# A change to a kernel

A Trainium2 kernel in Tile for eight cores. Each change is traced through the code before it is run; then its result is given, and at the end why.

## The inputs

From the reference program:

~~~python
kernel_name = 'mk_adaln_d1_jaxref_r8_e971c3'
~~~

The reference program's inputs, by name, type and shape, before any split over the cores:

~~~text
L0_attn_x: bfloat16 [1, 2048, 256]
L0_attn_w_qa: bfloat16 [256, 96]
L0_attn_q_a_norm_w: bfloat16 [96]
L0_attn_w_qb: bfloat16 [96, 3072]
L0_attn_w_kva: bfloat16 [256, 128]
L0_attn_kv_a_norm_w: bfloat16 [64]
L0_attn_w_kvb: bfloat16 [64, 4096]
L0_attn_w_o: bfloat16 [2048, 256]
L0_ffn_w_gate: bfloat16 [256, 8]
L0_ffn_wi_0: bfloat16 [8, 256, 128]
L0_ffn_wi_1: bfloat16 [8, 256, 128]
L0_ffn_wo: bfloat16 [8, 128, 256]
L0_c: bfloat16 [1, 256]
L0_wmod: bfloat16 [256, 1536]
~~~

## The kernel

This version passes the check below.

~~~python
from itertools import islice
import numpy as np
import ml_dtypes
import concourse.bass as bass
from concourse import mybir
BF = mybir.dt.bfloat16
F32 = mybir.dt.float32
ALU = mybir.AluOpType
ACTF = mybir.ActivationFunctionType
GROUPS = [list(range(8))]
S, D, H, NB = 2048, 256, 16, 16
QL, KL, DN, DR = 96, 64, 128, 64
SCALE = 1.0 / np.sqrt(192.0)
def input_shard_spec():
    ax = ("core_a", "core_b", "hbm")
    return {
        "L0_attn_w_qb": (None, ax),
        "L0_attn_w_kvb": (None, ax),
        "L0_attn_w_o": (ax, None),
    }
def _tables():
    inv = (1.0 / (10000.0 ** (np.arange(0, DR, 2, dtype=np.float32) / DR))).astype(np.float32)
    fr = np.outer(np.arange(S, dtype=np.float32), inv)
    emb = np.concatenate((fr, fr), -1)
    cos, sin = np.cos(emb), np.sin(emb)
    tok = np.concatenate((cos, sin), -1).reshape(2, 8, 8, 16, 128)
    tok = tok.transpose(2, 1, 3, 0, 4).reshape(8, 128, 2, 128)
    tra = np.stack((cos.T, sin.T), 1).reshape(DR, 2, 4, 512).transpose(2, 0, 1, 3)
    tra = np.concatenate((tra, tra), 1)
    con = np.zeros((128, 11, 128), np.float32)
    con[:, 0] = np.eye(128)
    con[:, 1] = np.triu(np.ones((128, 128)))
    con[:, 2] = -1e30 * np.tril(np.ones((128, 128)), -1)
    for e in range(8):
        con[e, 3 + e, :] = 1.0
    b = ml_dtypes.bfloat16
    return tok.astype(b), tra.astype(b), con.astype(b)
def kernel(tc, ins, outs):
    nc = tc.nc
    out = outs[0][0]
    x = ins["L0_attn_x"][0]
    tok_np, tra_np, con_np = _tables()
    tok_d = nc.inline_tensor(tok_np, name="tok_tab")
    tra_d = nc.inline_tensor(tra_np, name="tra_tab")
    con_d = nc.inline_tensor(con_np, name="con_tab")
    with tc.sbuf_pool(name="w", bufs=1) as wp, tc.sbuf_pool(name="a", bufs=2) as ap_, \
            tc.psum_pool(name="ps", bufs=1) as pp:
        def wt(shape, dt=BF, name=None):
            return wp.tile(shape, dt, name=name)
        def mm_ps(shape, dt=F32):
            return pp.tile(shape, dt, name="mm", tag="mm", bufs=2)
        pid = nc.sync.partition_id()
        xv = x.rearrange("(b r p) d -> r b p d", r=8, p=16)
        idt = wt([128, 3, 128], name="idt")
        esel = wt([128, 8, 128], name="esel")
        xt = [wt([128, D], name=f"xt{j}") for j in range(2)]
        cs = wt([128, 2, 128], name="cs")
        cT = wt([128, 2], name="cT")
        wmA = wt([128, 2, 512], name="wmA")
        wmB = wt([128, 2, 1024], name="wmB")
        wcat = wt([128, 2, 288], name="wcat")
        wqb = wt([QL, 384], name="wqb")
        wkvb = wt([KL, 512], name="wkvb")
        wo_a = wt([128, 2, 256], name="wo_a")
        wqn_b = wt([QL, 1], name="wqn_b")
        wkn_b = wt([KL, 1], name="wkn_b")
        wqn = wt([QL, 1], F32, name="wqn")
        wkn = wt([128, 1], F32, name="wkn")
        tra = [wt([128, 2, 512], name=f"tra{j}") for j in range(4)]
        wg = wt([128, 2, 8], name="wg")
        wi0 = [wt([128, 8, 128], name=f"wi0{k}") for k in range(2)]
        wi1 = [wt([128, 8, 128], name=f"wi1{k}") for k in range(2)]
        wo = wt([128, 8, 256], name="wo")
        wm = ins["L0_wmod"][:, :].rearrange("(k p) n -> p k n", p=128)
        nc.scalar.dma_start(out=cT[:], in_=ins["L0_c"][0].rearrange("(k p) -> p k", p=128))
        nc.scalar.dma_start(out=wmA[:], in_=wm[:, :, 0:512])
        nc.sync.dma_start(out=xt[0][:], in_=xv[bass.ds(pid, 1), 0:8])
        nc.sync.dma_start(out=idt[:], in_=con_d[:, 0:3, :])
        nc.sync.dma_start(out=wcat[:, :, 96:224], in_=ins["L0_attn_w_kva"][:, :].rearrange("(k p) n -> p k n", p=128))
        nc.sync.dma_start(out=wcat[:, :, 0:96], in_=ins["L0_attn_w_qa"][:, :].rearrange("(k p) n -> p k n", p=128))
        nc.sync.dma_start(out=xt[1][:], in_=xv[bass.ds(pid, 1), 8:16])
        nc.sync.dma_start(out=cs[:], in_=tok_d[bass.ds(pid, 1)].rearrange("o p j d -> (o p) j d"))
        nc.gpsimd.dma_start(out=wqn_b[:], in_=ins["L0_attn_q_a_norm_w"][:].rearrange("(p o) -> p o", o=1))
        nc.gpsimd.dma_start(out=wkn_b[:], in_=ins["L0_attn_kv_a_norm_w"][:].rearrange("(p o) -> p o", o=1))
        nc.sync.dma_start(out=wqb[:], in_=ins["L0_attn_w_qb"][:, :])
        nc.sync.dma_start(out=wkvb[:], in_=ins["L0_attn_w_kvb"][:, :])
        nc.sync.dma_start(out=tra[0][:], in_=tra_d[0])
        nc.sync.dma_start(out=tra[1][:], in_=tra_d[1])
        nc.sync.dma_start(out=wmB[:], in_=wm[:, :, 512:1536])
        nc.sync.dma_start(out=wo_a[:], in_=ins["L0_attn_w_o"][:, :].rearrange("(h p) n -> p h n", p=128))
        def after(dma, dep):
            tc.add_manual_dep(dma.ins, dep.ins.name,
                              mybir.DependencyInfo(mybir.DependencyClass.Sync, mybir.DependencyReason.DATA),
                              reason="bulk load after the gather's operands")
        bulk = [
            (tra[2][:], tra_d[2]),
            (wo[:], ins["L0_ffn_wo"][:, :, :].rearrange("e p n -> p e n")),
            (tra[3][:], tra_d[3]),
            (wg[:], ins["L0_ffn_w_gate"][:, :].rearrange("(k p) n -> p k n", p=128)),
            (wi0[0][:], ins["L0_ffn_wi_0"][:, 0:128, :].rearrange("e p m -> p e m")),
            (wi0[1][:], ins["L0_ffn_wi_0"][:, 128:256, :].rearrange("e p m -> p e m")),
            (wi1[0][:], ins["L0_ffn_wi_1"][:, 0:128, :].rearrange("e p m -> p e m")),
            (wi1[1][:], ins["L0_ffn_wi_1"][:, 128:256, :].rearrange("e p m -> p e m")),
            (esel[:], con_d[:, 3:11, :]),
        ]
        def load_after(dep):
            if bulk:
                dst, src = bulk.pop(0)
                after(nc.sync.dma_start(out=dst, in_=src), dep)
        ident = idt[:, 0]
        tri = idt[:, 1]
        nhalf = wt([128, 2], F32, name="nhalf")
        nc.gpsimd.memset(nhalf[:], -0.5)
        th = wt([128, 2], F32, name="th")
        sc2 = wt([128, 2], F32, name="sc2")
        sc = wt([128, 2], name="sc")
        def silu_c():
            nc.scalar.activation(out=th[:], in_=cT[:], func=ACTF.Tanh, scale=0.5)
            nc.vector.scalar_tensor_tensor(out=sc2[:], in0=th[:], scalar=1.0, in1=cT[:], op0=ALU.add, op1=ALU.mult)
            nc.vector.tensor_scalar(out=sc[:], in0=sc2[:], scalar1=0.5, scalar2=None, op0=ALU.mult)
        mod = wt([128, 8], F32, name="mod")
        def modcols(wm_, col0, dst):
            ps = mm_ps([128, 4])
            for m in range(4):
                for k in range(2):
                    nc.tensor.matmul(ps[:, m:m + 1], wm_[:, k, col0 + 128 * m:col0 + 128 * m + 128], sc[:, k:k + 1],
                                     start=(k == 0), stop=(k == 1))
            nc.vector.tensor_copy(out=mod[:, dst:dst + 2], in_=ps[:, 0:2])
            nc.vector.tensor_scalar(out=mod[:, dst + 2:dst + 4], in0=ps[:, 2:4], scalar1=1.0, scalar2=None, op0=ALU.add)
        def rot_cols(dst, src, n):
            d = dst.rearrange("p k (i two) -> p k i two", two=2)
            s = src.rearrange("p k (i two) -> p k i two", two=2)
            nc.gpsimd.tensor_scalar(out=d[:, :, :, 0], in0=s[:, :, :, 1], scalar1=-1.0, scalar2=0.0, op0=ALU.mult, op1=ALU.add)
            nc.gpsimd.tensor_copy(out=d[:, :, :, 1], in_=s[:, :, :, 0])
        def ln_stats(src, sl, tag):
            st = ap_.tile([128, 6], F32, name="st" + tag)
            nc.vector.bn_stats(out=st[sl], in_=src[sl])
            mv = ap_.tile([128, 2], F32, name="mv" + tag)
            nc.vector.bn_aggr(out=mv[sl], in_=st[sl])
            rs = ap_.tile([128, 1], F32, name="rs" + tag)
            nc.gpsimd.tensor_scalar(out=rs[sl], in0=mv[sl, 1:2], scalar1=1e-5, scalar2=None, op0=ALU.add)
            nc.gpsimd.tensor_tensor(out=rs[sl], in0=rs[sl], in1=nhalf[sl, 0:1], op=ALU.pow)
            return mv, rs
        def ln_apply(src, stats, mi, sl, hT, psum, tag, split, mid=None):
            mv, rs = stats
            xn = ap_.tile([128, 256], BF, name="xn" + tag)
            nc.vector.tensor_scalar(out=xn[sl], in0=src[sl], scalar1=mv[sl, 0:1], scalar2=rs[sl], op0=ALU.subtract, op1=ALU.mult)
            if mid:
                mid()
            for k in range(2):
                ps = psum([128, 128], BF)
                nc.tensor.transpose(ps[:, sl], xn[sl, 128 * k:128 * k + 128], idt[sl, 0, sl])
                if k and split:
                    nc.scalar.activation(out=hT[k][:, sl], in_=ps[:, sl], func=ACTF.Identity, scale=mod[:, mi + 3:mi + 4],
                                         bias=mod[:, mi + 1:mi + 2])
                else:
                    nc.vector.tensor_scalar(out=hT[k][:, sl], in0=ps[:, sl], scalar1=mod[:, mi + 2 + k:mi + 3 + k],
                                            scalar2=mod[:, mi + k:mi + k + 1], op0=ALU.mult, op1=ALU.add)
        kq = [wt([128, 8, 128], name=f"kq{i}") for i in range(4)]
        va = [wt([128, 8, 72], name=f"va{j}") for j in range(2)]
        wvo_all = wt([128, 8, 256], name="wvo_all")
        ya = [wt([128, n, 256], name=f"ya{n}{k}") for k, n in enumerate((8, 8))]
        o_in = [wt([128, 8, 128], name=f"oin{g}") for g in range(2)]
        mine = [wt([128, 2, 128], name=f"mine{j}") for j in range(2)]
        kt = [wt([128, 128], name=f"kt{j}") for j in range(2)]
        kT = [wt([128, 4, 8, 16], name=f"kT{i}") for i in range(4)]
        wn = wt([96, 128], name="wn")
        wc = wt([96, 2, 64], name="wc")
        wr = wt([96, 2, 64], name="wr")
        def big(shape, dt=F32):
            return pp.tile(shape, dt, name="s", tag="s", bufs=4)
        def warm(n, cols=512):
            ps = big([128, 512])
            for _ in range(n):
                nc.tensor.matmul(ps[:, 0:cols], ident, tra[0][:, 0, 0:cols], start=True, stop=True)
        def p1_a(j):
            return ln_stats(xt[j], slice(0, 128), "p")
        def p1_b(j, stats, mid=None):
            hT = [ap_.tile([128, 128], BF, name=f"hT{k}p") for k in range(2)]
            ln_apply(xt[j], stats, 0, slice(0, 128), hT, mm_ps, "p", True, mid)
            return hT
        def p1_c(j, hT):
            y = big([128, 288])
            for k in range(2):
                nc.tensor.matmul(y[:], hT[k][:], wcat[:, k], start=(k == 0), stop=(k == 1))
            ss = ap_.tile([128, 2], F32, name="ss")
            junk = ap_.tile([128, 96], F32, name="junk")
            nc.scalar.activation(out=junk[:], in_=y[:, 0:96], func=ACTF.Square, scale=float(96 ** -0.5), accum_out=ss[:, 0:1])
            nc.scalar.activation(out=junk[:, 0:64], in_=y[:, 96:160], func=ACTF.Square, scale=0.125, accum_out=ss[:, 1:2])
            return y, ss
        def p1_k(j, y):
            kr = ap_.tile([128, 128], F32, name="kr")
            nc.vector.tensor_tensor(out=kr[:], in0=y[:, 160:288], in1=cs[:, j], op=ALU.mult)
            nc.vector.tensor_tensor(out=kt[j][:, 64:128], in0=kr[:, 0:64], in1=kr[:, 64:128], op=ALU.add)
        def p1_r(ss):
            rr = ap_.tile([128, 2], F32, name="rr")
            nc.gpsimd.tensor_scalar(out=rr[:], in0=ss[:], scalar1=1e-6, scalar2=None, op0=ALU.add)
            nc.gpsimd.tensor_tensor(out=rr[:], in0=rr[:], in1=nhalf[:, 0:2], op=ALU.pow)
            return rr
        def p1_d(j, y, rr):
            qn = ap_.tile([128, 96], BF, name="qn")
            nc.vector.tensor_scalar(out=kt[j][:, 0:64], in0=y[:, 96:160], scalar1=rr[:, 1:2], scalar2=None, op0=ALU.mult)
            nc.scalar.activation(out=qn[:], in_=y[:, 0:96], func=ACTF.Copy, scale=rr[:, 0:1])
            return qn
        def p1_e(j, qn):
            psk, psq = big([128, 2, 64], BF), big([128, 2, 64], BF)
            nc.tensor.transpose(psk[:].rearrange("p c n -> p (c n)"), kt[j][:], ident)
            warm(1, 512 if j else 320)
            nc.tensor.transpose(psq[0:96].rearrange("p c n -> p (c n)"), qn[:], ident)
            nc.vector.tensor_scalar(out=mine[j][:, :, 0:64], in0=psk[:], scalar1=wkn[:], scalar2=None, op0=ALU.mult)
            nc.scalar.activation(out=mine[j][0:96, :, 64:128], in_=psq[0:96], func=ACTF.Copy, scale=wqn[:])
        cc, sems = None, []
        def send(dst, src, **pat):
            sem = sems.pop(0)
            inc = cc.remote_dma_broadcast_einops(dst, src, remote_sem=sem, **pat)
            cc.wait_inc(sem, inc, acquire=[dst])
        def gather_v(j):
            send(va[j][:, :, 0:64], kt[j][:, 0:64], repeat="R (b p) l -> S (R p) b l", sizes=dict(p=16))
        def gather_kq(j, m):
            send(kq[2 * j + m][:], mine[j][:, m], repeat="R p f -> S p R f")
        def kview(i):
            return kq[i][:, :, 0:64].rearrange("q r (b p) -> q b r p", p=16)
        def absorb_T():
            ps = mm_ps([128, 4, 128], BF)
            for h in range(2):
                nc.tensor.transpose(ps[:, h, 0:96], wqb[:, 192 * h:192 * h + 128], idt[0:96, 0, 0:96])
                nc.tensor.transpose(ps[:, 2 + h, 0:64], wkvb[:, 256 * h:256 * h + 128], idt[0:64, 0, 0:64])
                nc.tensor.transpose(ps[:, 2 + h, 64:128], wkvb[:, 256 * h + 128:256 * h + 256], idt[0:64, 0, 0:64])
            wT = wt([128, 4, 128], name="wT")
            nc.scalar.copy(out=wT[:, 0:2, 0:96], in_=ps[:, 0:2, 0:96])
            nc.scalar.copy(out=wT[:, 2:4], in_=ps[:, 2:4])
            return wT
        def absorb_mm():
            ps = mm_ps([128, 2, 64])
            for h in range(2):
                nc.tensor.matmul(ps[0:96, h], wT[:, h, 0:96], wT[:, 2 + h, 0:64], start=True, stop=True)
            nc.scalar.copy(out=wn[:], in_=ps[0:96].rearrange("p h n -> p (h n)"))
        wog = wt([128, 8, 256], name="wog")
        ga = wt([128, 256], F32, name="ga")
        gb = wt([128, 256], F32, name="gb")
        scb = wt([128, 2, 128], name="scb")
        wkn2 = wt([128, 1], F32, name="wkn2")
        wvo = wt([128, 256], name="wvo")
        def modrow(g, col0):
            ps = mm_ps([128, 256])
            for k in range(2):
                nc.tensor.matmul(ps[:], scb[:, k], wmB[:, k, col0:col0 + 256], start=(k == 0), stop=(k == 1))
            sg = ap_.tile([128, 256], F32, name="sg")
            mg = ap_.tile([128, 256], F32, name="mg")
            nc.vector.tensor_scalar(out=sg[:], in0=ps[:], scalar1=0.0, scalar2=0.5, op0=ALU.is_ge, op1=ALU.subtract)
            nc.vector.tensor_tensor(out=mg[:], in0=ps[:], in1=sg[:], op=ALU.mult)
            nc.vector.scalar_tensor_tensor(out=g[:], in0=mg[:], scalar=0.125, in1=sg[:], op0=ALU.max, op1=ALU.mult)
        def value_out():
            modrow(ga, 0)
            yield
            ps = mm_ps([128, 256])
            for h in range(2):
                nc.tensor.matmul(ps[64 * h:64 * h + 64], wT[:, 2 + h, 64:128], wo_a[:, h], start=True, stop=True)
            nc.vector.scalar_tensor_tensor(out=wvo[:], in0=ps[:], scalar=wkn2[:], in1=ga[:], op0=ALU.mult, op1=ALU.mult)
            send(wvo_all[:], wvo[:], repeat="R p f -> S p R f")
            yield
        def ffn_weights():
            modrow(gb, 768)
            modcols(wmB, 256, 4)
            yield
            for e in range(8):
                more.append(lambda e=e: nc.gpsimd.tensor_tensor(out=wog[:, e], in0=wo[:, e], in1=gb[:], op=ALU.mult))
        qts = {}
        rcs = wt([128, 4, 2, 4, 1], F32, name="rcs")
        def qproj(i):
            qa = kq[i][0:96, :, 64:128].rearrange("q r (b p) -> q b r p", p=16)
            qt = ap_.tile([128, 2, 512], BF, name="qt", bufs=4)
            qts[i] = qt
            psum = mm_ps if i else big
            t = []
            for k, w in enumerate((wc, wr)):
                ps = psum([128, 512])
                nc.tensor.matmul(ps[:], w[:].rearrange("p h n -> p (h n)"), qa, start=True, stop=True)
                if i == 0 and k == 1:
                    pe = ap_.tile([128, 512], BF, name="pe")
                    nc.scalar.copy(out=pe[:], in_=ps[:])
                    ps = pe
                t_ = ap_.tile([128, 512], BF, name=f"t{k}")
                nc.vector.tensor_tensor(out=t_[:], in0=ps[:], in1=tra[i][:, k], op=ALU.mult)
                t.append(t_)
            yield
            pn = psum([128, 512])
            nc.tensor.matmul(pn[:], wn[:], qa, start=True, stop=True)
            for h in range(2):
                if i < 2:
                    nc.scalar.copy(out=qt[0:64, h], in_=pn[64 * h:64 * h + 64])
                else:
                    nc.vector.tensor_copy(out=qt[0:64, h], in_=pn[64 * h:64 * h + 64])
                add = nc.gpsimd if i == 3 else nc.vector
                add.tensor_tensor(out=qt[64:128, h], in0=t[0][64 * h:64 * h + 64], in1=t[1][64 * h:64 * h + 64], op=ALU.add)
            yield
        okn = wt([1, 8], F32, name="okn")
        def count_safe():
            f = ap_.tile([128, 32], F32, name="f")
            r = rcs[:].rearrange("p i h s o -> p (i h s o)")
            nc.vector.tensor_scalar(out=f[:], in0=r, scalar1=float(np.exp(-60.0)), scalar2=None, op0=ALU.is_ge)
            f2 = ap_.tile([128, 32], F32, name="f2")
            cnt = ap_.tile([128, 1], F32, name="cnt")
            nc.vector.scalar_tensor_tensor(out=f2[:], in0=r, scalar=float(np.exp(50.0)), in1=f[:], op0=ALU.is_le,
                                           op1=ALU.mult, accum_out=cnt[:])
            cntb = ap_.tile([128, 1], BF, name="cntb")
            nc.vector.tensor_copy(out=cntb[:], in_=cnt[:])
            return cntb
        def share_safe(cntb):
            ps = mm_ps([1, 1])
            nc.tensor.matmul(ps[:], cntb[:], ones[:], start=True, stop=True)
            mine_ok = wt([1, 1], F32, name="mine_ok")
            nc.vector.tensor_copy(out=mine_ok[:], in_=ps[:])
            send(okn[:], mine_ok[:], repeat="R p f -> S p (R f)")
        def unsafe_flag():
            tot = ap_.tile([1, 1], F32, name="tot")
            nc.vector.reduce_sum(out=tot[:], in_=okn[:], axis=mybir.AxisListType.X)
            flag = wt([1, 1], mybir.dt.int32, name="flag")
            nc.vector.tensor_scalar(out=flag[:], in0=tot[:], scalar1=float(8 * 128 * 32), scalar2=None, op0=ALU.is_lt)
            return flag
        def exact(i):
            qt = qts[i]
            mx = ap_.tile([128, 8], F32, name="mx")
            for h in range(2):
                for sb in range(4):
                    part = ap_.tile([128, 4], F32, name="part")
                    for c in range(i + 1):
                        nk = 512 if c < i else 128 * sb + 128
                        ps = big([128, 512])
                        nc.tensor.matmul(ps[:, 0:nk], qt[:, h, 128 * sb:128 * sb + 128],
                                         kT[c][:].rearrange("q b r p -> q (b r p)")[:, 0:nk], start=True, stop=c < i)
                        if c == i:
                            nc.tensor.matmul(ps[:, 128 * sb:nk], idt[:, 2], ident, start=False, stop=True)
                        nc.vector.reduce_max(out=part[:, c:c + 1], in_=ps[:, 0:nk], axis=mybir.AxisListType.X)
                    nc.vector.reduce_max(out=mx[:, 4 * h + sb:4 * h + sb + 1], in_=part[:, 0:i + 1], axis=mybir.AxisListType.X)
            ng = ap_.tile([128, 8], BF, name="ng")
            nc.vector.tensor_scalar(out=ng[:], in0=mx[:], scalar1=-1.0, scalar2=None, op0=ALU.mult)
            ps = mm_ps([8, 128], BF)
            nc.tensor.transpose(ps[:], ng[:], ident)
            ngT = ap_.tile([8, 128], BF, name="ngT")
            nc.vector.tensor_copy(out=ngT[:], in_=ps[:])
            o = pp.tile([128, 2, 512], F32, name="o")
            ot = o[:, :, 0:260].rearrange("p h (s l) -> p h s l", l=65)
            for kb in range(4 * i + 4):
                j, b = divmod(kb, 8)
                r = max(0, kb - 4 * i)
                q0 = 128 * r
                kTb = kT[kb // 4][:, kb % 4].rearrange("q r p -> q (r p)")
                p = ap_.tile([128, 2, 512], BF, name="p", bufs=5)
                for h in range(2):
                    s = big([128, 512])
                    nc.tensor.matmul(s[:, q0:512], kTb, qt[:, h, q0:512], start=True, stop=False)
                    if kb >= 4 * i:
                        nc.tensor.matmul(s[:, q0:q0 + 128], ident, idt[:, 2], start=False, stop=False)
                    for sb in range(r, 4):
                        nc.tensor.matmul(s[:, 128 * sb:128 * sb + 128], esel[0:8, 4 * h + sb], ngT[:], start=False, stop=sb == 3)
                    nc.scalar.activation(out=p[:, h, q0:512], in_=s[:, q0:512], func=ACTF.Exp, scale=float(SCALE))
                for h in range(2):
                    for sb in range(r, 4):
                        nc.tensor.matmul(ot[:, h, sb], p[:, h, 128 * sb:128 * sb + 128], va[j][:, b, 0:65],
                                         start=(kb == 0 and sb == 0), stop=(kb == 4 * i + sb), skip_group_check=True)
            on = ap_.tile([128, 4, 128], BF, name="on")
            rc = rcs[:, i]
            nc.vector.reciprocal(out=rc, in_=ot[:, :, :, 64:65])
            nc.vector.tensor_tensor(out=on[:].rearrange("p s (h l) -> p h s l", h=2), in0=ot[:, :, :, 0:64],
                                    in1=rc.broadcast_to([128, 2, 4, 64]), op=ALU.mult)
            dst = o_in[i // 2][64 * (i % 2):64 * (i % 2) + 64]
            send(dst, on[:], rearrange="R (S p) b l -> S (b p) R l", sizes=dict(p=16))
        def attention():
            todo, o = [], {}
            orders = [[0, 1, 2, 3], [0, 4, 1, 5, 2, 6, 7, 3], [0, 1, 8, 2, 3, 9, 4, 5, 10, 6, 11, 7],
                      [0, 1, 2, 12, 3, 4, 5, 13, 6, 7, 8, 14, 9, 10, 15, 11]]
            def mask(i, kb, p):
                if i > 1 and kb >= 4 * i:
                    q0 = 128 * (kb - 4 * i)
                    nc.gpsimd.tensor_tensor(out=p[:, :, q0:q0 + 128], in0=p[:, :, q0:q0 + 128],
                                            in1=idt[:, 1:2].broadcast_to([128, 2, 128]), op=ALU.mult)
            def av(i, kb, p):
                j, b = divmod(kb, 8)
                if kb == 0:
                    o[0] = pp.tile([128, 2, 512], F32, name="o")
                    o[1] = ap_.tile([128, 4, 128], BF, name="on")
                ot = o[0][:, :, 0:260].rearrange("p h (s l) -> p h s l", l=65)
                last = kb == orders[i][-1]
                for h in range(2):
                    for sb in range(max(0, kb - 4 * i), 4):
                        nc.tensor.matmul(ot[:, h, sb], p[:, h, 128 * sb:128 * sb + 128], va[j][:, b, 0:65],
                                         start=(kb == 0 and sb == 0), stop=last or i == 0 and kb == sb, skip_group_check=True)
                if not last:
                    return
                on, rc = o[1], rcs[:, i]
                nc.vector.reciprocal(out=rc, in_=ot[:, :, :, 64:65])
                nc.vector.tensor_tensor(out=on[:].rearrange("p s (h l) -> p h s l", h=2), in0=ot[:, :, :, 0:64],
                                        in1=rc.broadcast_to([128, 2, 4, 64]), op=ALU.mult)
                dst = o_in[i // 2][64 * (i % 2):64 * (i % 2) + 64]
                send(dst, on[:], rearrange="R (S p) b l -> S (b p) R l", sizes=dict(p=16))
            for i in range(4):
                for t, kb in enumerate(orders[i]):
                    qt = qts[i]
                    q0 = 128 * max(0, kb - 4 * i)
                    kTb = kT[kb // 4][:, kb % 4].rearrange("q r p -> q (r p)")
                    neg = kb >= 4 * i and i < 2
                    p = ap_.tile([128, 2, 512], BF, name="p", bufs=5)
                    for h in range(2):
                        s = big([128, 512])
                        nc.tensor.matmul(s[:, q0:512], kTb, qt[:, h, q0:512], start=True, stop=not neg)
                        if neg:
                            nc.tensor.matmul(s[:, q0:q0 + 128], ident, idt[:, 2], start=False, stop=True)
                        load_after(nc.scalar.activation(out=p[:, h, q0:512], in_=s[:, q0:512], func=ACTF.Exp, scale=float(SCALE)))
                    if todo:
                        mask(*todo[-1])
                    todo.append((i, kb, p))
                    yield i, t
                    if len(todo) > 2:
                        av(*todo.pop(0))
            mask(*todo[-1])
            while todo:
                av(*todo.pop(0))
        ones = wt([128, 1], name="ones")
        nc.vector.memset(ones[:], 1.0)
        x1s = [wt([128, 256], F32, name=f"x1{g}") for g in range(2)]
        hTs = [[wt([128, 128], name=f"hT{g}{k}") for k in range(2)] for g in range(2)]
        def project(g, sl, tail=False):
            n = sl.stop - sl.start
            tag = f"o{g}{sl.start}"
            psb = big if tail else mm_ps
            oT = ap_.tile([128, 8, n], BF, name="oT" + tag, bufs=1)
            for q in range(2):
                ps = psb([128, 4, n], BF)
                for r in range(4):
                    nc.tensor.transpose(ps[:, r], o_in[g][sl, 4 * q + r], idt[sl, 0, sl])
                if tail:
                    nc.scalar.copy(out=oT[:, 4 * q:4 * q + 4], in_=ps[:])
                else:
                    nc.vector.tensor_copy(out=oT[:, 4 * q:4 * q + 4], in_=ps[:])
            yield
            ps = psb([128, 256])
            for r in range(8):
                nc.tensor.matmul(ps[sl], oT[:, r], wvo_all[:, r], start=(r == 0), stop=(r == 7))
                if r == 3 and not tail:
                    yield
            nc.vector.tensor_tensor(out=x1s[g][sl], in0=ps[sl], in1=xt[g][sl], op=ALU.add)
            stats = ln_stats(x1s[g], sl, tag)
            yield
            yield
            yield
            ln_apply(x1s[g], stats, 4, sl, hTs[g], psb, tag, tail)
            yield
        def ffn(g, sl, tail=False):
            hT, x1 = hTs[g], x1s[g]
            n = sl.stop - sl.start
            ne = 512 // n
            tag = f"f{g}{sl.start}"
            psb = big if tail else mm_ps
            def small(shape, dt=F32, nm=""):
                return ap_.tile(shape, dt, name=nm + tag, bufs=1)
            def hidden(ww, q):
                hh = psb([128, ne, n])
                for e in range(ne):
                    for k in range(2):
                        nc.tensor.matmul(hh[:, e], ww[k][:, ne * q + e], hT[k][:, sl], start=(k == 0), stop=(k == 1))
                return hh
            def split(es):
                h = (es.stop - es.start) // 2
                return [slice(es.start, es.start + h), slice(es.start + h, es.stop)] if tail else [es]
            lg = mm_ps([128, 8])
            for k in range(2):
                nc.tensor.matmul(lg[sl], hT[k][:, sl], wg[:, k], start=(k == 0), stop=(k == 1))
            if not tail:
                ls = small([128, 8], nm="ls")
                nc.vector.tensor_copy(out=ls[sl], in_=lg[sl])
                lg = ls
            m8, ex, ee = (small([128, 8], nm=nm) for nm in ("m8", "ex", "ee"))
            gg, gs, rg = small([128, 8], BF, nm="gg"), small([128, 1], nm="gs"), small([128, 1], nm="rg")
            gT = small([8, n], BF, nm="gT")
            it = small([128, 8, n], BF, nm="it")
            nc.vector.max(out=m8[sl], in_=lg[sl])
            nc.vector.tensor_scalar(out=ex[sl], in0=lg[sl], scalar1=m8[sl, 0:1], scalar2=None, op0=ALU.subtract)
            def gates():
                nc.scalar.activation(out=ee[sl], in_=ex[sl], func=ACTF.Exp)
                nc.vector.scalar_tensor_tensor(out=gg[sl], in0=lg[sl], scalar=m8[sl, 1:2], in1=ee[sl], op0=ALU.is_ge, op1=ALU.mult,
                                               accum_out=gs[sl])
            def gate_sums():
                nc.vector.tensor_scalar(out=rg[sl], in0=gs[sl], scalar1=0.5, scalar2=None, op0=ALU.mult)
                nc.vector.reciprocal(out=rg[sl], in_=rg[sl])
            def gatesT():
                ps = mm_ps([8, n], BF)
                nc.tensor.transpose(ps[:], gg[sl], idt[sl, 0, sl])
                nc.vector.tensor_copy(out=gT[:], in_=ps[:])
            def gate_rows(q):
                G = mm_ps([128, ne, n])
                for e in range(ne):
                    nc.tensor.matmul(G[:, e], esel[0:8, ne * q + e], gT[:], start=True, stop=True)
                return G
            def act(tt, h0, es):
                nc.scalar.activation(out=tt[:, es], in_=h0[:, es], func=ACTF.Tanh, scale=0.5)
            def silu2(tt, h0, es):
                nc.vector.scalar_tensor_tensor(out=tt[:, es], in0=tt[:, es], scalar=1.0, in1=h0[:, es], op0=ALU.add, op1=ALU.mult)
            if tail:
                h0 = hidden(wi0, 0)
                a, b = split(slice(0, 8))
                tt = ap_.tile([128, 8, n], BF, name="tt")
                act(tt, h0, a)
                gates()
                act(tt, h0, b)
                h1 = hidden(wi1, 0)
                hs = ap_.tile([128, 8, n], BF, name="hs")
                nc.scalar.copy(out=hs[:], in_=h1[:])
                silu2(tt, h0, a)
                yield
                gatesT()
                silu2(tt, h0, b)
                nc.vector.tensor_tensor(out=tt[:], in0=tt[:], in1=hs[:], op=ALU.mult)
                yield
                G = gate_rows(0)
                gs_ = ap_.tile([128, 8, n], BF, name="Gs")
                for es in (a, b):
                    nc.scalar.copy(out=gs_[:, es], in_=G[:, es])
                for es in (a, b):
                    nc.vector.tensor_tensor(out=it[:, es], in0=tt[:, es], in1=gs_[:, es], op=ALU.mult)
                gate_sums()
                yield
            else:
                bb = []
                for q in range(8 // ne):
                    h0 = hidden(wi0, q)
                    tt = ap_.tile([128, ne, n], BF, name="tt")
                    act(tt, h0, slice(0, ne))
                    yield
                    if q == 0:
                        gates()
                    h1 = hidden(wi1, q)
                    yield
                    silu2(tt, h0, slice(0, ne))
                    nc.vector.tensor_tensor(out=tt[:], in0=tt[:], in1=h1[:], op=ALU.mult)
                    bb.append(tt)
                gatesT()
                gate_sums()
                yield
                for q in range(8 // ne):
                    G = gate_rows(q)
                    nc.vector.tensor_tensor(out=it[:, ne * q:ne * q + ne], in0=bb[q][:], in1=G[:], op=ALU.mult)
                    yield
            ps = psb([128, 256])
            for e in range(8):
                nc.tensor.matmul(ps[sl], it[:, e], wog[:, e], start=(e == 0), stop=(e == 7))
            ym = small([128, 256], BF, nm="ym")
            nc.vector.scalar_tensor_tensor(out=ym[sl], in0=ps[sl], scalar=rg[sl], in1=x1[sl], op0=ALU.mult, op1=ALU.add)
            b0, b1 = sl.start // 16, sl.stop // 16
            send(ya[g][:, b0:b1], ym[sl], repeat="R (b p) f -> S (R p) b f", sizes=dict(p=16))
            r0, r1 = 1024 * g + 128 * b0, 1024 * g + 128 * b1
            nc.sync.dma_start(out=out[r0:r1].rearrange("(b q) d -> q b d", q=128), in_=ya[g][:, b0:b1])
            yield
        side, more = [], []
        def step():
            while side:
                try:
                    next(side[0])
                    return
                except StopIteration:
                    side.pop(0)
        def drain(g):
            for _ in g:
                pass
        ET = mybir.EngineType
        shared = [t[:] for t in (*kq, *ya, *o_in, wvo_all, okn)] + [t[:, :, 0:64] for t in va]
        with tc.manual_schedule(engines={ET.PE, ET.Activation, ET.DVE, ET.Pool}), \
                tc.collective(replica_groups=GROUPS, shared_outs=shared, sems=15) as cc:
            sems = list(cc.sems)
            silu_c()
            for j in range(2):
                nc.gpsimd.memset(mine[j][96:128, :, 64:128], 0.0)
                nc.gpsimd.memset(va[j][:, :, 64:65], 1.0)
            for k in range(2):
                nc.vector.tensor_copy(out=scb[:, k], in_=sc[:, k:k + 1].broadcast_to([128, 128]))
            nc.vector.memset(wkn[:], 1.0)
            st0 = p1_a(0)
            modcols(wmA, 0, 0)
            rot_cols(wcat[:, :, 224:288], wcat[:, :, 160:224], 64)
            st1 = []
            h0_ = p1_b(0, st0, lambda: st1.extend(p1_a(1)))
            nc.vector.tensor_copy(out=wkn[0:64], in_=wkn_b[:])
            nc.vector.tensor_copy(out=wqn[:], in_=wqn_b[:])
            for h in range(2):
                nc.vector.tensor_scalar(out=wkn2[64 * h:64 * h + 64], in0=wkn_b[:], scalar1=4.0, scalar2=None, op0=ALU.mult)
            y0, ss0 = p1_c(0, h0_)
            h1_ = p1_b(1, st1)
            p1_k(0, y0)
            rr0 = p1_r(ss0)
            qn0 = p1_d(0, y0, rr0)
            gather_v(0)
            y1, ss1 = p1_c(1, h1_)
            warm(1, 384)
            p1_e(0, qn0)
            gather_kq(0, 0)
            gather_kq(0, 1)
            p1_k(1, y1)
            rr1 = p1_r(ss1)
            wqbr = wqb[:].rearrange("p (h n) -> p h n", h=2)[:, :, 128:192]
            nc.gpsimd.tensor_copy(out=wc[:], in_=wqbr)
            rot_cols(wr[:], wqbr, 64)
            wT = absorb_T()
            warm(2)
            qn1 = p1_d(1, y1, rr1)
            absorb_mm()
            warm(1)
            p1_e(1, qn1)
            gather_kq(1, 0)
            gather_v(1)
            gather_kq(1, 1)
            nc.vector.tensor_copy(out=kT[0][:], in_=kview(0))
            drain(qproj(0))
            warm(2)
            def kcopies(*js):
                for i in js:
                    nc.vector.tensor_copy(out=kT[i][:], in_=kview(i))
                yield
            qp = [None] + [qproj(i) for i in (1, 2, 3)]
            pre = [project(0, slice(0, 128)), project(1, slice(0, 64)), project(1, slice(64, 128), True)]
            full, lo, hi = slice(0, 128), slice(0, 64), slice(64, 128)
            f0, f2, f3 = ffn(0, full), ffn(1, lo, True), ffn(1, hi, True)
            side.extend((qp[1], kcopies(1), qp[2], value_out(), kcopies(2, 3), qp[3], ffn_weights(), pre[0], islice(f0, 7), pre[1]))
            for i, kb in attention():
                if i == 0 or 1 < kb < 14 and (i, kb) != (2, 3):
                    step()
                if more and (i, kb) > (2, 5):
                    more.pop(0)()
                if kb == 4 * i + 3 and i < 3:
                    drain(qp[i + 1])
            while side:
                step()
            next(f2)
            drain(f0)
            next(f2)
            warm(2)
            next(pre[2])
            next(f2)
            next(pre[2])
            drain(f2)
            cntb = count_safe()
            warm(2)
            share_safe(cntb)
            warm(2)
            drain(pre[2])
            next(f3)
            warm(1)
            next(f3)
            next(f3)
            flag = unsafe_flag()
            drain(f3)
        bad = nc.values_load(flag[0:1, 0:1], min_val=0, max_val=1)
        with tc.If(bad != 0):
            with tc.collective(replica_groups=GROUPS, shared_outs=[t[:] for t in (*ya, *o_in)], sems=7) as cc:
                sems = list(cc.sems)
                for i in range(4):
                    drain(qproj(i))
                    exact(i)
                for g in range(2):
                    drain(project(g, slice(0, 128)))
                    drain(ffn(g, slice(0, 128)))
~~~

## The check

Each version is built for the chip and then run in the instruction-level simulator with its race detector on. The run must end, and the outputs must be finite and agree with the reference within bounds. A version can fail by a data race, a semaphore race, a deadlock, NaN or inf, wrong values, a read of memory that it has not written, or a refusal by the build. The simulator fills memory that was never written with NaN and refuses most reads of bytes that still belong to an earlier tile. Tile gives a tile its slot at its first write; tiles of one tag take their slots in the order in which the code first writes them, while other ready work may be reordered; a deadlock over slots is found when the kernel is built.

## Change 1, to the kernel above

~~~diff
--- before.py
+++ after.py
@@ -422,6 +422,7 @@
         hTs = [[wt([128, 128], name=f"hT{g}{k}") for k in range(2)] for g in range(2)]
         def project(g, sl, tail=False):
             n = sl.stop - sl.start
+            unit = 0.26
             tag = f"o{g}{sl.start}"
             psb = big if tail else mm_ps
             oT = ap_.tile([128, 8, n], BF, name="oT" + tag, bufs=1)
@@ -433,15 +434,16 @@
                     nc.scalar.copy(out=oT[:, 4 * q:4 * q + 4], in_=ps[:])
                 else:
                     nc.vector.tensor_copy(out=oT[:, 4 * q:4 * q + 4], in_=ps[:])
-            yield
+                if q or not tail:
+                    yield unit
             ps = psb([128, 256])
             for r in range(8):
                 nc.tensor.matmul(ps[sl], oT[:, r], wvo_all[:, r], start=(r == 0), stop=(r == 7))
-                if r == 3 and not tail:
-                    yield
+                if r % 2 and r < 7 and not tail:
+                    yield unit
             nc.vector.tensor_tensor(out=x1s[g][sl], in0=ps[sl], in1=xt[g][sl], op=ALU.add)
             stats = ln_stats(x1s[g], sl, tag)
-            yield
+            yield unit
             yield
             yield
             ln_apply(x1s[g], stats, 4, sl, hTs[g], psb, tag, tail)
@@ -459,6 +461,14 @@
                 for e in range(ne):
                     for k in range(2):
                         nc.tensor.matmul(hh[:, e], ww[k][:, ne * q + e], hT[k][:, sl], start=(k == 0), stop=(k == 1))
+                return hh
+            def hidden_halves(ww, q):
+                hh = psb([128, ne, n])
+                for e in range(ne):
+                    for k in range(2):
+                        nc.tensor.matmul(hh[:, e], ww[k][:, ne * q + e], hT[k][:, sl], start=(k == 0), stop=(k == 1))
+                    if e == ne // 2 - 1:
+                        yield 0.26
                 return hh
             def split(es):
                 h = (es.stop - es.start) // 2
@@ -523,24 +533,24 @@
             else:
                 bb = []
                 for q in range(8 // ne):
-                    h0 = hidden(wi0, q)
+                    h0 = yield from hidden_halves(wi0, q)
                     tt = ap_.tile([128, ne, n], BF, name="tt")
                     act(tt, h0, slice(0, ne))
-                    yield
+                    silu2(tt, h0, slice(0, ne))
+                    yield 0.26
                     if q == 0:
                         gates()
-                    h1 = hidden(wi1, q)
-                    yield
-                    silu2(tt, h0, slice(0, ne))
+                    h1 = yield from hidden_halves(wi1, q)
                     nc.vector.tensor_tensor(out=tt[:], in0=tt[:], in1=h1[:], op=ALU.mult)
                     bb.append(tt)
+                    yield 0.26
                 gatesT()
                 gate_sums()
-                yield
+                yield 0.1
                 for q in range(8 // ne):
                     G = gate_rows(q)
                     nc.vector.tensor_tensor(out=it[:, ne * q:ne * q + ne], in0=bb[q][:], in1=G[:], op=ALU.mult)
-                    yield
+                    yield 0.26
             ps = psb([128, 256])
             for e in range(8):
                 nc.tensor.matmul(ps[sl], it[:, e], wog[:, e], start=(e == 0), stop=(e == 7))
@@ -552,13 +562,22 @@
             nc.sync.dma_start(out=out[r0:r1].rearrange("(b q) d -> q b d", q=128), in_=ya[g][:, b0:b1])
             yield
         side, more = [], []
-        def step():
-            while side:
+        credit = [0.0]
+        def step(rate=0.3):
+            credit[0] = min(credit[0], 0.0) + rate
+            k = 0
+            while k < len(side) and credit[0] > 0:
                 try:
-                    next(side[0])
+                    cost = next(side[k])
+                except StopIteration:
+                    side.pop(k)
+                    continue
+                if cost is not None:
+                    credit[0] -= cost
+                elif side[0] is pre[1]:
+                    k += 1
+                else:
                     return
-                except StopIteration:
-                    side.pop(0)
         def drain(g):
             for _ in g:
                 pass
@@ -619,9 +638,11 @@
             pre = [project(0, slice(0, 128)), project(1, slice(0, 64)), project(1, slice(64, 128), True)]
             full, lo, hi = slice(0, 128), slice(0, 64), slice(64, 128)
             f0, f2, f3 = ffn(0, full), ffn(1, lo, True), ffn(1, hi, True)
-            side.extend((qp[1], kcopies(1), qp[2], value_out(), kcopies(2, 3), qp[3], ffn_weights(), pre[0], islice(f0, 7), pre[1]))
+            side.extend((qp[1], kcopies(1), qp[2], value_out(), kcopies(2, 3), qp[3], ffn_weights(), pre[0], islice(f0, 11)))
             for i, kb in attention():
-                if i == 0 or 1 < kb < 14 and (i, kb) != (2, 3):
+                if (i, kb) == (3, 5):
+                    side.insert(0, pre[1])
+                if i == 0 or 1 < kb and (i, kb) != (2, 3):
                     step()
                 if more and (i, kb) > (2, 5):
                     more.pop(0)()
~~~

### Trace

1. Hunks, in order.
 - `project`: adds `unit = 0.26`. The yield after the q loop becomes `if q or not tail: yield unit` inside it. The yield at r == 3 becomes yields at r = 1, 3, 5. The first yield after `ln_stats` carries `unit`. Touched: the PSUM tag "mm" (2 slots), held across yields.
 - `ffn`: `hidden_halves`, a generator that yields 0.26 half way through an "mm" tile.
 - `ffn`, non-tail branch: `silu2` moves to directly after `act`; costs are attached to the yields. Touched: `tt` (tag "tt", 2 slots), h0, h1, G (all "mm").
 - `step`: credit scheduling; goes past `pre[1]` to `side[1]` on a bare yield.
 - Main loop: `islice(f0, 11)`; `pre[1]` inserted at (3,5); steps also at (3,14) and (3,15).

2. Does the tail path of `project` keep its number of yields? `next(pre[2])` is called twice and then drained. With tail, q=0 gives no yield and q=1 gives one; the r yields are blocked by `not tail`; then come the yield after the stats, two bare ones, and the one after `ln_apply`. That is five in all, as before. The first `next` still ends after the oT copies and the second after `ln_stats`. This path is unchanged.

3. Does `islice(f0, 11)` stop at the right place? For `full`, n = 128, ne = 4, so q = 0, 1. Each q yields once in h0 (e == 1), once after `silu2`, once in h1, and once after the append: 4. Two trips give 8, `gate_sums` gives 9, two gate rows give 11. The generator then rests before `ps = psb([128, 256])`, the same point that 7 marked before. The later `drain(f0)` runs the final matmuls, the send and the store.

4. Is the early part of the schedule unmoved? Bare yields return from `step` after one item, and `min(credit, 0) + 0.3` gives 0.3 each time. i=0: qp1, qp1, kcopies(1), qp2. i=1, from t=2: qp2, two of value_out, kcopies(2,3), two of qp3. (2,2): ffn_weights. So kT[1] is written before i=1 and kT[2], kT[3] before i=2. The drains of qp[1] to qp[3] find finished work. `more` is filled at (2,2) and emptied from (2,6) to (3,1), so wog is written before the last matmuls of f0.

5. `pre[0]` by hand. (2,4): ffn_weights ends, q=0 costs 0.26 and leaves 0.04, q=1 leaves -0.22. (2,5): r=1, -0.18. (2,6): r=3, -0.14. (2,7): r=5, -0.10. (2,8): r=7, the add and the stats, -0.06. (2,9) and (2,10): bare. (2,11): `ln_apply`. Is o_in[0] sent before (2,4)? The last `av` of i=1 pops after the yield at (2,1), since `todo` then holds (1,7), (2,0), (2,1), and its `send` follows in that call with its `wait_inc(..., acquire=[dst])`. The send comes before the first transpose in the code. `ps` stays open over several trips, but attention uses only tags "s" and "o".

6. f0's first trip. (3,2): pre[0] pops; logits and the first half of h0 leave 0.04; second half, `act`, `silu2` leave -0.22. (3,3): `gates` and half of h1, -0.18. (3,4): the other half, the multiply, the append, -0.14. Its inputs `hTs[0]` were written at (2,11). Within h0 each e runs k=0 with start and k=1 with stop before the next e, so a half boundary falls on a closed group. A later start clears bits in the bank and not the finished columns, as the Trainium skill's PSUM page states. No read of hh occurs before both halves are issued.

7. `pre[1]`. At (3,5) it goes in front with credit 0.16: q=0, -0.10. o_in[1] partitions 0:64 come from i=2, whose last `av` pops after the yield at (3,1), so the send precedes. (3,6): q=1, -0.06. (3,7): r=1, -0.02. (3,8): r=3 leaves 0.02, then r=5, -0.24. (3,9): r=7 and the stats, -0.20. (3,10): bare, k becomes 1, f0 q=1 half h0, -0.16. (3,11): bare, then the rest of h0, `act`, `silu2`, -0.12. (3,12): `ln_apply`, bare, then half of h1, -0.08. (3,13): pre[1] ends and is popped at k=0; f0 finishes h1, -0.04. (3,14): gatesT leaves 0.16, gate row 0 leaves -0.10. (3,15): gate row 1, -0.06.

8. Can the two "mm" slots lock up? At (3,5) f0 has consumed h1 and holds none, so `pre[1]` has both slots through r=7, and its `ps` is read by the add at (3,9) before f0 moves. Across (3,10) to (3,11) f0 holds a half h0, but the `pre[1]` call in between is only a bare yield. At (3,12) h0 has already been read by `silu2` when `ln_apply` takes its two tiles. The half h1 held into (3,13) meets only the exhausted generator. Moving `silu2` up also means that h0 and h1 no longer overlap. Never more than two live tiles wait on a third.

9. Is the moved `silu2` legal? It reads `tt` from SBUF and h0 from PSUM: one PSUM input on VectorE, writing SBUF. `tt` was written by `act` just before on ScalarE, and Tile orders the pair. The multiply by h1 still follows it. `bb` keeps two "tt" tiles until the gate rows at (3,14) and (3,15), both before `next(f2)` writes the third "tt" tile.

10. Does `while side: step()` end? After (3,15) credit is -0.06; the next step gives 0.24, the islice raises StopIteration and is popped, and `side` is empty. `pre` is bound before the first `step` call, so the closure resolves. `ffn` remains a generator and `yield from` returns hh.

11. Is f2 fed? It reads `hTs[1]` columns 0:64 and `x1s[1]`, written by pre[1] at the latest at (3,12). `hidden` itself survives for the tail. In the fallback the drains ignore yield values. Sends keep their order and number, since the moved pieces contain no send before `drain(f0)`, so the 15 semaphores pair up as before.

12. Weighing: the riskiest new access is a half-filled hh held while another generator takes "mm" tiles. It is closed by `silu2(tt, h0, slice(0, ne))` before the yield and by pre[1] yielding None only after its `ps` is read. No fault was met; the version is expected to pass, with a little doubt over slot handling.

Verdict before the run: it passes the check (chance of passing: 92 in 100).

### Result

The version passed the check.

## Why change 1 passed

A near version deadlocked:

~~~text
concourse.bass_interp.DeadlockException: Deadlock detected!
Tile mm_967 (needed by I-968, InstMatmult from kernel.py::432) is waiting for a slot of tag 'mm' (without tag= or offset=, a tile's tag is its name) of pool 'ps' (bufs=2); all of that tag's slots are held by mm_896, mm_926.
If the tiles on a line above must be live at the same time, raise bufs= for their tag or give some of them another tag.
Core 0, ins I-969, InstMatmult from kernel.py::432 deadlocked waiting for instruction I-968, InstMatmult from kernel.py::432 to start in instruction I-969
[cut]
~~~

From that version to this one:

~~~diff
--- before.py
+++ after.py
@@ -537,12 +537,12 @@
                     tt = ap_.tile([128, ne, n], BF, name="tt")
                     act(tt, h0, slice(0, ne))
+                    silu2(tt, h0, slice(0, ne))
                     yield 0.26
                     if q == 0:
                         gates()
                     h1 = yield from hidden_halves(wi1, q)
-                    yield 0.26
-                    silu2(tt, h0, slice(0, ne))
                     nc.vector.tensor_tensor(out=tt[:], in0=tt[:], in1=h1[:], op=ALU.mult)
                     bb.append(tt)
+                    yield 0.26
                 gatesT()
                 gate_sums()
~~~

The change splits two generators, `f0` and `pre[1]`, into small pieces that take turns on tag "mm" (`bufs=2`). The weak place is (3,5), where `side.insert(0, pre[1])` puts `project` ahead of a paused `f0`.

By the credit count, `f0` runs both halves of h0 at (3,2), `gates` and half of h1 at (3,3), and the rest of h1 at (3,4). In this version `silu2(tt, h0, slice(0, ne))` has already read h0, and the multiply by h1 precedes `yield 0.26`. So `f0` rests with no unread "mm" tile.

In the near version that yield stood after h1 and before `silu2`, so h0, read by `act` alone, still awaited `silu2`, and h1 the multiply. The message names a third tile, mm_967, wanted by a matmul at kernel.py::432, with both slots held by mm_896 and mm_926. Counted from the hunk headers, 432 is `project`'s transpose. The two holders are likely h0 and h1 of q = 0. Their last readers, `silu2` and the multiply, came later in the code, behind the tile that was waiting.

The rule under `manual_schedule`: when all slots of the tag are held and the holders' last readers are kept in the written order behind work on the waiting tile, that tile cannot start. Later, `pre[1]` yields None only once its own `ps` is read.

On a chip. No chip run of this version is shown, and a pass in the simulator leaves that open.

The trace in hindsight. The forecast was right. Step 8 decided it: at (3,5) "f0 has consumed h1 and holds none", which is just what the near version lacked. Steps 6 and 7 gave the credit count behind it, and it recounts correctly.

Step 4 is false in "`more` is filled at (2,2)". The appends in `ffn_weights` follow its `yield`, so they run at (2,4). The eight pops still run from (2,6) to (3,1), so its conclusion stands.

The pass settles the slot doubt of step 12 for this simulated build. No step rested on left-out lines.

To carry over. When generators that share a two-slot PSUM tag are split and interleaved, list at each yield the tiles whose last reader is still to come, and check that the generator resumed next can get its slots before those readers come in the code.
